# A change to a kernel

A Trainium2 kernel in raw Bass. Each change is traced through the code before it is run; then its result is given, and at the end why.

## The inputs

From the reference program:

~~~python
kernel_name = 'mk_recurrent_d1_jaxref_r8_11203b'
_drawn_inputs = setup_inputs
def setup_inputs(seed: int=0):
    np.random.seed(seed)
    _w = jnp.asarray
    def _L0_attn_setup():
        import jax, jax.numpy as jnp
        import numpy as np
        B, S, E, H = (2, 256, 512, 32)
        D = E // H
        ROPE_BASE = 10000.0
        MASK_VAL = -66504.0
        def _rope(x, cos, sin):
            x1, x2 = jnp.split(x, 2, axis=-1)
            return jnp.concatenate([x1 * cos - x2 * sin, x2 * cos + x1 * sin], axis=-1)
        key = jax.random.key(seed)
        k1, k2, k3, k4, k5 = jax.random.split(key, 5)
        return {'hidden_states': jax.random.normal(k1, (B, S, E), dtype=jnp.float32), 'qkv_w': jax.random.normal(k2, (E, 3 * E), dtype=jnp.float32) * 0.02, 'qkv_b': jax.random.normal(k3, (3 * E,), dtype=jnp.float32) * 0.02, 'out_w': jax.random.normal(k4, (E, E), dtype=jnp.float32) * 0.02, 'out_b': jax.random.normal(k5, (E,), dtype=jnp.float32) * 0.02}
    _L0_attn_in = _L0_attn_setup()
    def _L0_ffn_setup():
        import jax, jax.numpy as jnp
        import numpy as np
        LORA_SCALE = 16.0 / jnp.sqrt(16.0)
        TOP_K = 2
        key = jax.random.key(seed)
        k1, k2, k3, k4 = jax.random.split(key, 4)
        B_, S, D, O, E, R = (4, 256, 512, 512, 4, 16)
        x = jax.random.normal(k1, (B_, S, D), dtype=jnp.float32)
        router_w = jax.random.normal(k2, (E, D), dtype=jnp.float32) * 0.02
        A = jax.random.normal(k3, (E, R, D), dtype=jnp.float32) * 0.02
        B = jax.random.normal(k4, (O,), dtype=jnp.float32)
        B = jax.random.normal(k4, (E, O, R), dtype=jnp.float32) * 0.02
        return {'x': x, 'router_w': router_w, 'A': A, 'B': B}
    _L0_ffn_in = _L0_ffn_setup()
    _d = {'L0_attn_hidden_states': _L0_attn_in['hidden_states'], 'L0_attn_qkv_w': _L0_attn_in['qkv_w'], 'L0_attn_qkv_b': _L0_attn_in['qkv_b'], 'L0_attn_out_w': _L0_attn_in['out_w'], 'L0_attn_out_b': _L0_attn_in['out_b'], 'L0_ffn_router_w': _L0_ffn_in['router_w'], 'L0_ffn_A': _L0_ffn_in['A'], 'L0_ffn_B': _L0_ffn_in['B']}
    _x0 = _d['L0_attn_hidden_states']
    _d['L0_attn_hidden_states'] = jax.random.normal(jax.random.fold_in(jax.random.key(seed), 1), (4, 256, 512), dtype=_x0.dtype)
    del _x0
    return _d
def setup_inputs(seed=0):
    import zlib
    import numpy as np
    out = dict(_drawn_inputs(seed))
    spreads = {}
    factors = {'L0_attn_qkv_w': 8.0,
     'L0_attn_qkv_b': 8.0,
     'L0_attn_out_w': 8.0,
     'L0_attn_out_b': 33.827,
     'L0_ffn_router_w': 8.0,
     'L0_ffn_A': 8.0,
     'L0_ffn_B': 8.0}
    for name, (base, spread) in spreads.items():
        noise = np.random.default_rng([zlib.crc32(name.encode()), seed]).standard_normal(out[name].shape)
        drawn = base * np.exp(spread * noise) if base else spread * noise
        out[name] = jnp.asarray(drawn.astype(out[name].dtype))
    for name, factor in factors.items():
        out[name] = (out[name] * factor).astype(out[name].dtype)
    return out
~~~

## The kernel

This version passes the check below. Parts that the changes do not touch are left out, as marked.

~~~python
from contextlib import ExitStack
import concourse.bass as bass
from concourse import mybir
from concourse.alu_op_type import AluOpType as ALU
F32 = mybir.dt.float32
F32R = mybir.dt.float32r
BF16 = mybir.dt.bfloat16
ACT = mybir.ActivationFunctionType
AX = mybir.AxisListType
P = 128
# ... lines 11 to 75 stand in the diff
    H, D = 32, 16
    HALF = D // 2
    NE, R = 4, 16
    ER = NE * R
    NT = S // P
    KC = E // P
    NU = H // 4
    NG = NU // 2
    SCALE = 1.0 / D ** 0.5
    LORA_SCALE = 16.0 / 16.0 ** 0.5
    EPS = 1e-5
    WC = w_all.shape[1]
    VCUT = 18
    COLS = [(0, E), (E, 2 * E), (2 * E, 2 * E + VCUT * D), (2 * E + VCUT * D, WC)]
    MID = (H - VCUT) * D
    MASK_ID = 163.0
# ... lines 92 to 103 stand in the diff
        def psum(name):
            return ctx.enter_context(nc.psum_tensor(name, [P, 512], F32))
        def sem(name):
            return ctx.enter_context(nc.semaphore(name))
        xs = sb("xs", [P, NB * NT, E])
        xn = sb("xn", [P, NT, E])
        ctx_n = xn
        x_hi = sb("x_hi", [P, NT, KC, P], F32R)
        x_lo = sb("x_lo", [P, NT, KC, P], F32R)
        w_hi = sb("w_hi", [P, KC, WC], F32R)
        w_lo = sb("w_lo", [P, KC, WC], F32R)
        wo_hi = sb("wo_hi", [P, KC, E], F32R)
        wo_lo = sb("wo_lo", [P, KC, E], F32R)
        bias_rows = sb("bias_rows", [2, WC + E], F32R)
        ones_rows = sb("ones_rows", [2, P], F32R)
        minus_row = sb("minus_row", [2, 1])
        expert_out = sb("expert_out", [ER, E])
# ... lines 121 to 126 left out
        stack = sb("stack", [P, 2, H, S], BF16)
        v_ones = sb("v_ones", [P, 2, NT, H, D + 1])
        probs = sb("probs", [P, 6, 512])
        o_t = sb("o_t", [P, NU, S])
        ctx_hi = sb("ctx_hi", [P, KC, P], F32R)
        ctx_lo = sb("ctx_lo", [P, KC, P], F32R)
        fin = sb("fin", [P, 2, E])
        ident = sb("ident", [P, P])
        ident_b = sb("ident_b", [P, P], BF16)
        mask_id = sb("mask_id", [P, P], BF16)
        tri_row = sb("tri_row", [P, P], BF16)
        tri_col = sb("tri_col", [P, P], BF16)
# ... lines 139 to 141 left out
        ln_rs = sb("ln_rs", [P, NT, 1])
        neg_half = sb("neg_half", [P, NT, 1])
        mx = sb("mx", [P, 2, NT, 8])
# ... lines 145 to 151 stand in the diff
        g_eq = sb("g_eq", [P, NT, NE, NE])
        g_rank = sb("g_rank", [P, NT, NE])
        g_max = sb("g_max", [P, NT, 1])
# ... lines 155 to 157 left out
        gm_t = sb("gm_t", [ER, S])
        w_raw = stack[:, :, :, :].rearrange("p a h s -> p (a h s)").bitcast(F32)
        wo_raw = probs[:, :, :].rearrange("p a n -> p (a n)")[:, 0:KC * E].rearrange("p (k n) -> p k n", k=KC)
        bias_raw = qk_rot[0:2, :, :, :].rearrange("p a b n -> p (a b n)")
        bias_hi = o_t[0:2, :, :].rearrange("p a n -> p (a n)")
        w_at, at = [], 0
        for c0, c1 in ((0, E), (E, 2 * E), (2 * E, WC)):
            w_at.append((c0, c1, w_raw[:, at:at + KC * (c1 - c0)].rearrange("p (k n) -> p k n", k=KC)))
# ... lines 166 to 173 stand in the diff
        ident_ready, masks_ready, v_ones_ready = sem("ident_ready"), sem("masks_ready"), sem("v_ones_ready")
        stack_ones = sem("stack_ones")
        w_hi_done, w_lo_done = sem("w_hi_done"), sem("w_lo_done")
        bias_step = sem("bias_step")
        dve_step = sem("dve_step")
# ... lines 179 to 186 stand in the diff
        row_full, row_max = sem("row_full"), sem("row_max")
        mp_ready, m_copied = sem("mp_ready"), sem("m_copied")
        m_in = [sem("m_in0"), sem("m_in1")]
        t_full, exp_done = sem("t_full"), sem("exp_done")
        o_full, o_copied = sem("o_full"), sem("o_copied")
        o_zeroed = sem("o_zeroed")
        ch_ready = sem("ch_ready")
        gate_dl, gate_exp, gm_ready = sem("gate_dl"), sem("gate_exp"), sem("gm_ready")
# ... lines 195 to 211 stand in the diff
            x_v = x.rearrange("b (t p) e -> b p t e", p=P)
            w_v = w_all.rearrange("(k p) n -> p k n", p=P)
            sp.dma_start(xs[:, 0:NT, :], x_v[0]).then_inc(x_in[0], 16)
            for i, (c0, c1, raw) in enumerate(w_at):
                sp.dma_start(raw, w_v[:, :, c0:c1]).then_inc(w_in[i], 16)
# ... lines 217 to 219 left out
            for b in range(1, NB):
                sp.dma_start(xs[:, b * NT:(b + 1) * NT, :], x_v[b]).then_inc(x_in[b], 16)
            for step in ORDER:
                kind = step[0]
                if kind == "stack":
                    _, b, u = step
# ... lines 226 to 228 left out
                    if b:
                        sp.wait_ge(t_full, 3 * (NU * (b - 1) + u + 1))
# ... lines 231 to 238 stand in the diff
            for q in stored:
                sp.wait_ge(q, 16 * (NB * NT // 2))
        @block.gpsimd
        def _(pool):
            n = [0]
            def link(ins):
                n[0] += 1
                ins.then_inc(pool_step, 1)
                pool.wait_ge(pool_step, n[0])
            def masked(tile, value, op, step, mult):
                link(pool.memset(tile[:, :], value))
                return pool.affine_select(out=tile[:, :], in_=tile[:, :], compare_op=op, fill=0.0, base=0,
                                          pattern=[[step, tile.shape[1]]], channel_multiplier=mult)
            link(pool.memset(neg_half[:, :, :], -0.5))
            masked(ident, 1.0, ALU.is_equal, -1, 1).then_inc(ident_ready, 1)
            pool.memset(ones_rows[:, :].bitcast(F32), 1.0).then_inc(bias_step, 1)
            link(pool.memset(minus_row[:, :], -1.0))
            pool.affine_select(out=minus_row[:, :], in_=minus_row[:, :], compare_op=ALU.is_gt, fill=0.0, base=0,
                               pattern=[[1, 1]], channel_multiplier=1).then_inc(bias_step, 1)
            masked(ident_b, 1.0, ALU.is_equal, -1, 1).then_inc(masks_ready, 1)
            masked(mask_id, MASK_ID, ALU.is_equal, -1, 1).then_inc(masks_ready, 1)
            masked(tri_row, MASK_TRI, ALU.is_gt, -1, 1).then_inc(masks_ready, 1)
            masked(tri_col, MASK_TRI, ALU.is_gt, 1, -1).then_inc(masks_ready, 1)
            pool.memset(v_ones[:, :, :, :, D:D + 1].rearrange("p a t h d -> p (a t h) d"), 1.0).then_inc(v_ones_ready, 1)
            for step in ORDER:
                kind = step[0]
                if kind == "ln_stats":
# ... lines 266 to 283 stand in the diff
        @block.scalar
        def _(act):
# ... lines 286 to 289 left out
            def weights_hi(i):
                c0, c1, raw = w_at[i]
                act.wait_ge(w_in[i], 16)
                nc.scalar.activation(w_hi[:, :, c0:c1], raw, ACT.Copy).then_inc(w_hi_done, 1)
            weights_hi(0)
            act.wait_ge(bias_in, 32)
# ... lines 296 to 302 stand in the diff
                    nc.scalar.activation(wo_hi[:, :, :], wo_raw, ACT.Copy).then_inc(w_hi_done, 1)
                if kind == "xt":
# ... lines 305 to 311 stand in the diff
                    _, b, t, w = step
                    wait_misc_full(act, step)
                    if b and nth[step] % 4 == 0:
                        for u in range(NU):
                            act.wait_ge(stack_in[u], 96 * b)
# ... lines 317 to 324 stand in the diff
                    elif b == 0:
                        act.wait_ge(v_ones_ready, 1)
                    h0, h1 = (0, VCUT) if c == 2 else (VCUT, H)
                    cols = (h1 - h0) * D
                    if c == 3:
                        nc.scalar.activation(ar[:, b % 2, t, :], misc(step)[:, cols:cols + ER + NE],
                                             ACT.Copy).then_inc(ar_v_ready, 1)
                    nc.scalar.activation(v_ones[:, b % 2, t, h0:h1, 0:D],
                                         misc(step)[:, 0:cols].rearrange("p (h d) -> p h d", d=D),
                                         ACT.Copy).then_inc(misc_freed(step), 1)
                if kind == "mt":
                    s = step[1]
                    b, g = s // NG, s % NG
# ... lines 338 to 340 left out
                    nc.scalar.activation(m_rows[:, s % 2, :], misc(step)[0:24, 0:P].bitcast(BF16),
                                         ACT.Copy).then_inc(misc_freed(step), 1)
                    wait_misc_read(act, step)
                    if b:
# ... lines 345 to 360 stand in the diff
                    act.wait_ge(o_full, U + 1)
                    if b:
# ... lines 363 to 375 stand in the diff
                    b = step[1]
                    act.wait_ge(gate_dl, b + 1)
                    nc.scalar.activation(g_exp[:, :, :], g_exp[:, :, :], ACT.Exp).then_inc(gate_exp, 1)
                if kind == "delta":
                    _, b, t = step
# ... lines 381 to 384 left out
                    nc.scalar.activation(fin[:, f % 2, :], misc(step)[:, :], ACT.Tanh,
                                         scale=0.5).then_inc(tanh_done, 1)
        @block.vector
        def _(dve):
            n = [0]
            def link(ins):
                n[0] += 1
                ins.then_inc(dve_step, 1)
                dve.wait_ge(dve_step, n[0])
            def weights_lo(i):
                c0, c1, raw = w_at[i]
                dve.wait_ge(w_hi_done, i + 1)
                dve.tensor_tensor(w_lo[:, :, c0:c1], raw, w_hi[:, :, c0:c1].bitcast(F32),
                                  ALU.subtract).then_inc(w_lo_done, 1)
            link(dve.memset(before[:, :, :], 0.0))
            for e in range(1, NE):
# ... lines 401 to 412 stand in the diff
                        last = dve.scalar_tensor_tensor(bias_rows[:, o:o + c1 - c0], bias_hi[:, c0:c1],
                                                        minus_row[:, 0:1], bias_raw[:, c0:c1], ALU.mult, ALU.add)
                    last.then_inc(bias_step, 1)
                    weights_lo(1)
# ... lines 417 to 423 stand in the diff
                if kind == "ln_stats":
                    b = step[1]
# ... lines 426 to 428 left out
                    link(last)
                    for t in range(NT):
                        dve.bn_aggr(ln_mv[:, t, :], ln_st[:, t, :]).then_inc(stats_ready, 1)
                if kind == "ln_apply":
# ... lines 433 to 437 left out
                if kind == "xt":
                    _, b, t = step
# ... lines 440 to 447 stand in the diff
                        dve.wait_ge(rope_done, r - 1)
                    q = misc(step)[:, :].rearrange("p (h d) -> p h d", d=D)
                    dve.tensor_tensor(qk_rot[:, t, w, :].rearrange("p (h d) -> p h d", d=D), q,
                                      cos_t[:, t:t + 1, :].broadcast_to([P, H, D]), ALU.mult)
                    dve.tensor_tensor(
                        rope_sin_part[:, r % 2, :].rearrange("p (h a d) -> p h a d", a=2, d=HALF),
                        misc(step)[:, :].rearrange("p (h a d) -> p h a d", a=2, d=HALF)[:, :, ::-1, :],
                        sin_t[:, t, :].rearrange("p (a d) -> p a d", a=2).unsqueeze(1).broadcast_to([P, H, 2, HALF]),
                        ALU.mult).then_inc(misc_freed(step), 1)
                if kind == "qkt":
                    _, b, t, w = step
                    r = nth[step]
# ... lines 460 to 464 left out
                    dve.tensor_tensor(rest, misc(step)[:, :].rearrange("p (g n) -> p g n", g=4), pw[:, 0, :, :],
                                      ALU.subtract).then_inc(misc_freed(step), 1)
                    wait_misc_read(dve, step)
# ... lines 468 to 486 stand in the diff
                    if s >= 2:
                        wait_misc_full(dve, ("mt", s - 2))
                    m, mp = mx[:, s % 2, :, :], m_parts[:, s % 2, :, :, :]
                    link(dve.tensor_scalar(mp[:, :, 0, :], m, -1.0, None, ALU.mult))
                    link(dve.scalar_tensor_tensor(m_rest[:, :, :], m, -1.0, mp[:, :, 0, :], ALU.mult, ALU.subtract))
                    link(dve.tensor_copy(mp[:, :, 1, :], m_rest[:, :, :]))
                    dve.tensor_tensor(mp[:, :, 2, :], m_rest[:, :, :], mp[:, :, 1, :],
                                      ALU.subtract).then_inc(mp_ready, 1)
                if kind == "otok":
# ... lines 496 to 505 stand in the diff
                    dve.wait_ge(ch_ready, nth[step] + 1)
                    dve.tensor_tensor(ctx_lo[:, :, :], misc(step)[:, :].rearrange("p (k n) -> p k n", k=KC),
                                      ctx_hi[:, :, :].bitcast(F32), ALU.subtract).then_inc(misc_freed(step), 1)
                if kind == "gate_a":
# ... lines 510 to 512 left out
                    for t in range(NT):
                        of_j = lg[:, t:t + 1, :].broadcast_to([P, NE, NE])
                        of_e = lg[:, t, :].unsqueeze(2).broadcast_to([P, NE, NE])
                        dve.tensor_tensor(g_gt[:, t, :, :], of_j, of_e, ALU.is_gt)
                        last = dve.tensor_tensor(g_eq[:, t, :, :], of_j, of_e, ALU.is_equal)
                    link(last)
                    for t in range(NT):
                        last = dve.tensor_tensor(g_eq[:, t, :, :], g_eq[:, t, :, :], before[:, :, :], ALU.mult)
                    link(last)
# ... lines 522 to 526 left out
                if kind == "gate_b":
# ... lines 528 to 531 left out
                    link(dve.tensor_reduce(g_sum[:, :, :], g_exp[:, :, :], AX.X, ALU.add))
                    link(dve.reciprocal(g_sum[:, :, :], g_sum[:, :, :]))
                    link(dve.scalar_tensor_tensor(g_exp[:, :, :], g_exp[:, :, :], LORA_SCALE,
                                                  g_sum[:, :, :].broadcast_to([P, NT, NE]), ALU.mult, ALU.mult))
                    for t in range(NT):
                        last = dve.tensor_tensor(gm[:, t, :].rearrange("p (e r) -> p e r", r=R),
                                                 ar[:, b % 2, t, 0:ER].rearrange("p (e r) -> p e r", r=R),
                                                 g_exp[:, t, :].unsqueeze(2).broadcast_to([P, NE, R]), ALU.mult)
                    last.then_inc(gm_ready, 1)
                if kind == "gmt":
                    wait_misc_full(dve, step)
                    dve.tensor_copy(gm_t[:, :], misc(step)[0:ER, 0:S]).then_inc(misc_freed(step), 1)
                if kind == "delta":
                    _, b, t = step
                    f = NT * b + t
# ... lines 547 to 554 stand in the diff
                    dve.scalar_tensor_tensor(fin[:, f % 2, :], fin[:, f % 2, :], 0.5, misc(step)[:, :], ALU.mult,
# ... lines 556 to 571 stand in the diff
                    if b == 0 and t == 0:
                        pe.wait_ge(ident_ready, 1)
# ... lines 574 to 645 stand in the diff
                    pe.wait_ge(exp_done, 3 * U + 3)
# ... lines 647 to 664 stand in the diff
                if kind == "otok":
                    _, b, half, t = step
                    pe.wait_ge(o_copied, NU * b + 4 * half + 4)
# ... lines 668 to 674 stand in the diff
                        wait_misc_read(pe, ("otok", b, half, t))
# ... lines 676 to 701 stand in the diff
    import concourse.bacc as bacc
    from concourse.bass_utils import run_bass_kernel_spmd
    x = np.ascontiguousarray(L0_attn_hidden_states)
    NB, S, E = x.shape
    H, D = 32, 16
    w_all = np.concatenate([L0_attn_qkv_w, np.transpose(L0_ffn_A.reshape(-1, E)), np.transpose(L0_ffn_router_w)], axis=1)
    bias = np.concatenate([L0_attn_qkv_b, L0_attn_out_b])[None, :]
    w_out = L0_attn_out_w.reshape(4, 8, D, E).transpose(1, 0, 2, 3).reshape(E, E)
    experts_b = np.transpose(L0_ffn_B, (0, 2, 1)).reshape(-1, E)
    half = D // 2
    inv_freq = (1.0 / np.float32(10000.0) ** (np.arange(half, dtype=np.float32) / np.float32(half))).astype(np.float32)
    ang = np.arange(S, dtype=np.float32)[:, None] * inv_freq[None, :]
# ... lines 714 to 725 left out
~~~

## The check

Each version is built for the chip and then run in the instruction-level simulator with its race detector on. The run must end, and the outputs must be finite and agree with the reference within bounds. A version can fail by a data race, a semaphore race, a deadlock, NaN or inf, wrong values, a read of memory that it has not written, or a refusal by the build. The simulator fills memory that was never written with NaN and refuses most reads of bytes that still belong to an earlier tile.

## Change 1, to the kernel above

~~~diff
--- before.py
+++ after.py
@@ -11,65 +11,71 @@
 MASK = -66504.0
 def plan(NB, NU):
     NG = NU // 2
-    order = [("ln_stats", 0), ("ln_apply", 0), ("xt", 0, 0), ("xt", 0, 1)]
-    order += [("proj", 0, t, w) for w in range(2) for t in range(2)]
-    order += [("qkt", 0, t, w) for w in range(2) for t in range(2)]
-    order += [("stack", 0, u) for u in range(NU)]
-    order += [("proj", 0, t, c) for t in range(2) for c in (2, 3)]
+    COST = {"row": 4, "tt": 4, "pv": 9, "mt": 1, "xt": 4, "proj": 7, "qkt": 4, "otok": 4, "ctxt": 4, "gmt": 2,
+            "delta": 9, "wo": 7}
+    def proj(b, t, c):
+        return [("proj", b, t, c, k) for k in range(4)]
+    def wo(b, t):
+        return [("wo", b, t, k) for k in range(4)]
+    def attention(s):
+        rows = [("row", 6 * s + i) for i in range(6)] if s < NB * NG else [None] * 6
+        cols = [("tt", 6 * (s - 1) + i) for i in range(6)] if 1 <= s <= NB * NG else [None] * 6
+        A = 2 * s - 2
+        pvs = [[("pv", U), ("ov", U)] if 0 <= U < NB * NU else [] for U in (A - 1, A)]
+        split, mt = ([("msplit", s)], [("mt", s)]) if s < NB * NG else ([], [])
+        r, c = [[x] if x else [] for x in rows], [[x] if x else [] for x in cols]
+        return (r[0] + c[0] + r[1] + c[1] + r[2] + c[2] + r[3] + pvs[0] + r[4] + c[3] + r[5] + c[4] + split + c[5]
+                + mt + pvs[1])
     def fill(b, g):
         n, last, out = b + 1, b - 1, []
-        if g == 0:
+        if g == 0 and n < NB:
+            out += [("ln_stats", n), ("ln_apply", n), ("xt", n, 0), ("xt", n, 1)]
+            out += proj(n, 0, 0) + proj(n, 1, 0) + proj(n, 0, 1)
+        if g == 0 and 0 < b < NB:
+            out += [("stack", b, NU - 2), ("stack", b, NU - 1)]
+        if g == 1:
             if n < NB:
-                out += [("ln_stats", n), ("ln_apply", n), ("xt", n, 0), ("xt", n, 1)]
-                out += [("proj", n, 0, 0), ("proj", n, 1, 0), ("proj", n, 0, 1)]
-            if 0 < b < NB:
-                out += [("stack", b, NU - 2), ("stack", b, NU - 1)]
-        if g == 1:
+                out += proj(n, 1, 1)
             if last >= 0:
                 out += [("otok", last, h, t) for h in range(2) for t in range(2)]
-                out += [("gate_a", last)]
             if n < NB:
-                out += [("proj", n, 1, 1)]
-                out += [("qkt", n, t, w) for w in range(2) for t in range(2)]
-                out += [("stack", n, 0), ("stack", n, 1), ("proj", n, 0, 2)]
-            if last >= 0:
-                out += [("gate_b", last), ("gmt", last)]
+                for w in range(2):
+                    for t in range(2):
+                        out += [("qkt", n, t, w)]
+                out += [("stack", n, 0), ("stack", n, 1)] + proj(n, 0, 2)
         if g == 2:
             if last >= 0:
-                out += [("ctxt", last, 0), ("delta", last, 0), ("wo", last, 0)]
+                out += [("ctxt", last, 0), ("delta", last, 0)]
             if n < NB:
-                out += [("proj", n, 0, 3), ("proj", n, 1, 2), ("stack", n, 2), ("stack", n, 3)]
+                out += proj(n, 0, 3)
+            if last >= 0:
+                out += wo(last, 0)
+            if n < NB:
+                out += proj(n, 1, 2) + [("stack", n, 2), ("stack", n, 3)]
         if g == 3:
             if last >= 0:
-                out += [("ctxt", last, 1), ("delta", last, 1), ("wo", last, 1)]
+                out += [("ctxt", last, 1), ("delta", last, 1)]
             if n < NB:
-                out += [("proj", n, 1, 3), ("stack", n, 4), ("stack", n, 5)]
+                out += proj(n, 1, 3) + [("stack", n, 4), ("stack", n, 5)]
+            if last >= 0:
+                out += wo(last, 1)
+            if b < NB:
+                out += [("gate_a", b), ("gate_b", b), ("gmt", b)]
         return out
+    order = [("ln_stats", 0), ("ln_apply", 0), ("xt", 0, 0), ("xt", 0, 1)]
+    order += proj(0, 0, 0) + proj(0, 1, 0) + proj(0, 0, 1) + [("qkt", 0, 0, 0)] + proj(0, 1, 1)
+    order += [("qkt", 0, 1, 0), ("qkt", 0, 0, 1), ("qkt", 0, 1, 1)]
+    order += [("stack", 0, u) for u in range(NU)]
+    order += proj(0, 0, 2) + proj(0, 1, 2) + proj(0, 0, 3) + proj(0, 1, 3)
     for s in range(NB * NG + NG):
-        b, g = s // NG, s % NG
-        main = []
-        if s < NB * NG:
-            main += [("row", 2 * s)]
-        if 1 <= s <= NB * NG:
-            main += [("tt", 2 * s - 2)]
-        if s < NB * NG:
-            main += [("row", 2 * s + 1)]
-        if 1 <= s <= NB * NG:
-            main += [("pv", 2 * s - 2), ("tt", 2 * s - 1), ("ov", 2 * s - 2), ("pv", 2 * s - 1)]
-        if s < NB * NG:
-            main += [("msplit", s)]
-        if 1 <= s <= NB * NG:
-            main += [("ov", 2 * s - 1)]
-        if s < NB * NG:
-            main += [("mt", s)]
-        more = fill(b, g)
-        done = 0
-        for i, m in enumerate(main):
-            order.append(m)
-            upto = len(more) * (i + 1) // len(main)
-            order += more[done:upto]
-            done = upto
-        order += more[done:]
+        lists = [attention(s), fill(s // NG, s % NG)]
+        whole = [max(1, sum(COST.get(x[0], 0) for x in part)) for part in lists]
+        done = [0, 0]
+        while lists[0] or lists[1]:
+            i = 0 if lists[0] and (not lists[1] or done[0] * whole[1] <= done[1] * whole[0]) else 1
+            step = lists[i].pop(0)
+            done[i] += COST.get(step[0], 0)
+            order.append(step)
     return order
 def bass_attention_times_silu_lora(nc, x, w_all, bias, w_out, experts_b, rope_cos, rope_sin, out):
     NB, S, E = x.shape
@@ -92,12 +98,16 @@
     MASK_TRI = MASK / SCALE / MASK_ID
     assert NT == 2 and WC == 3 * E + ER + NE and MASK_TRI == -1632.0
     ORDER = plan(NB, NU)
-    nth, seen, misc_no = {}, {}, {}
+    nth, seen, misc_no, banked = {}, {}, {}, 0
     for step in ORDER:
         nth[step] = seen.get(step[0], 0)
         seen[step[0]] = nth[step] + 1
-        if step[0] in ("xt", "proj", "qkt", "otok", "ctxt", "gmt", "delta", "wo", "mt"):
-            misc_no[step] = len(misc_no)
+        first = step[0] not in ("proj", "wo") or step[-1] == 0
+        if step[0] in ("xt", "proj", "qkt", "otok", "ctxt", "gmt", "delta", "wo", "mt") and first:
+            misc_no[step] = banked
+            banked += 1
+        elif not first:
+            misc_no[step] = misc_no[step[:-1] + (0,)]
     with ExitStack() as ctx:
         def sb(name, shape, dt=F32):
             return ctx.enter_context(nc.sbuf_tensor(name, shape, dt))
@@ -145,7 +155,8 @@
         m_parts = sb("m_parts", [P, 2, NT, 3, 8], BF16)
         m_rest = sb("m_rest", [P, NT, 8])
         m_rows = sb("m_rows", [24, 2, S], BF16)
-        rsum = sb("rsum", [P, 2, 16])
+        NMISC = 3
+        rsum = sb("rsum", [P, NMISC, 16])
         ar = sb("ar", [P, 2, NT, ER + NE])
         before = sb("before", [P, NE, NE])
         g_gt = sb("g_gt", [P, NT, NE, NE])
@@ -166,8 +177,8 @@
             at += KC * (c1 - c0)
         row_bank = [psum("row_bank0"), psum("row_bank1")]
         t_bank = [psum("t_bank0"), psum("t_bank1")]
-        o_bank = [psum("o_bank0"), psum("o_bank1")]
-        misc_bank = [psum("misc_bank0"), psum("misc_bank1")]
+        o_bank = psum("o_bank")
+        misc_bank = [psum(f"misc_bank{i}") for i in range(NMISC)]
         x_in = [sem(f"x_in{b}") for b in range(NB)]
         w_in = [sem(f"w_in{i}") for i in range(3)]
         wo_in, bias_in, eb_in, rope_in = sem("wo_in"), sem("bias_in"), sem("eb_in"), sem("rope_in")
@@ -179,8 +190,8 @@
         pool_step = sem("pool_step")
         stats_ready, rstd_ready, xn_ready = sem("stats_ready"), sem("rstd_ready"), sem("xn_ready")
         xh_ready, ar_v_ready = sem("xh_ready"), sem("ar_v_ready")
-        misc_full = sem("misc_full")
-        misc_free = [sem("misc_free0"), sem("misc_free1")]
+        misc_full = [sem(f"misc_full{i}") for i in range(NMISC)]
+        misc_free = [sem(f"misc_free{i}") for i in range(NMISC)]
         rope_done = sem("rope_done")
         qh_ready, parts_ready = sem("qh_ready"), sem("parts_ready")
         stack_in = [sem(f"stack_in{u}") for u in range(NU)]
@@ -195,17 +206,17 @@
         tanh_done, out_ready = sem("tanh_done"), sem("out_ready")
         stored = [sem("stored0"), sem("stored1")]
         def misc(step):
-            return misc_bank[misc_no[step] % 2]
+            return misc_bank[misc_no[step] % NMISC]
         def misc_freed(step):
-            return misc_free[misc_no[step] % 2]
+            return misc_free[misc_no[step] % NMISC]
         def wait_misc_full(eng, step):
-            eng.wait_ge(misc_full, misc_no[step] + 1)
+            eng.wait_ge(misc_full[misc_no[step] % NMISC], misc_no[step] // NMISC + 1)
         def wait_misc_free(eng, step):
-            if misc_no[step] >= 2:
-                eng.wait_ge(misc_freed(step), misc_no[step] // 2)
+            if misc_no[step] >= NMISC:
+                eng.wait_ge(misc_freed(step), misc_no[step] // NMISC)
         def wait_misc_read(eng, step):
-            eng.wait_ge(misc_freed(step), misc_no[step] // 2 + 1)
-        rope_no = {step: i for i, step in enumerate(s for s in ORDER if s[0] == "proj" and s[3] < 2)}
+            eng.wait_ge(misc_freed(step), misc_no[step] // NMISC + 1)
+        rope_no = {step: i for i, step in enumerate(s for s in ORDER if s[0] == "proj" and s[3] < 2 and s[4] == KC - 1)}
         block = ctx.enter_context(nc.Block())
         @block.sync
         def _(sp):
@@ -231,8 +242,8 @@
                     for slot, (qp, kp) in enumerate(((0, 0), (0, 1), (0, 2), (1, 0), (1, 1), (2, 0))):
                         sp.dma_start(stack[D * slot:D * (slot + 1), :, 4 * u:4 * u + 4, :],
                                      parts[D * u:D * (u + 1), qp:4 + kp:3 + kp - qp, :, :]).then_inc(stack_in[u], 16)
-                if kind == "wo":
-                    _, b, t = step
+                if kind == "wo" and step[3] == KC - 1:
+                    _, b, t, k = step
                     f = NT * b + t
                     sp.wait_ge(out_ready, f + 1)
                     sp.dma_start(out[b, t * P:(t + 1) * P, :], fin[:, f % 2, :]).then_inc(stored[f % 2], 16)
@@ -266,18 +277,18 @@
                     pool.wait_ge(stats_ready, NT * (nth[step] + 1))
                     link(pool.tensor_scalar(ln_ve[:, :, :], ln_mv[:, :, 1:2], EPS, None, ALU.add))
                     pool.tensor_tensor(ln_rs[:, :, :], ln_ve[:, :, :], neg_half[:, :, :], ALU.pow).then_inc(rstd_ready, 1)
-                if step == ("proj", 0, 0, 0):
+                if step == ("proj", 0, 0, 0, 0):
                     pool.wait_ge(w_lo_done, 3)
                     pool.memset(stack[96:128, 1, :, :], 1.0).then_inc(stack_ones, 1)
                     pool.wait_ge(stack_ones, 1)
-                if kind == "proj" and step[3] < 2:
-                    _, b, t, w = step
+                if kind == "proj" and step[3] < 2 and step[4] == KC - 1:
+                    _, b, t, w, k = step
                     r = rope_no[step]
                     wait_misc_read(pool, step)
                     pool.tensor_tensor(qk_rot[:, t, w, :], qk_rot[:, t, w, :], rope_sin_part[:, r % 2, :],
                                        ALU.add).then_inc(rope_done, 1)
-                if kind == "wo":
-                    _, b, t = step
+                if kind == "wo" and step[3] == KC - 1:
+                    _, b, t, k = step
                     f = NT * b + t
                     wait_misc_read(pool, step)
                     pool.tensor_tensor(fin[:, f % 2, :], fin[:, f % 2, :], xs[:, f, :], ALU.add).then_inc(out_ready, 1)
@@ -296,7 +307,7 @@
             nc.scalar.activation(bias_hi.bitcast(F32R), bias_raw, ACT.Copy).then_inc(bias_step, 1)
             for step in ORDER:
                 kind = step[0]
-                if step == ("proj", 0, 0, 0):
+                if step == ("proj", 0, 0, 0, 0):
                     weights_hi(1)
                     weights_hi(2)
                     act.wait_ge(wo_in, 16)
@@ -305,7 +316,7 @@
                     _, b, t = step
                     wait_misc_full(act, step)
                     if b:
-                        wait_misc_full(act, ("proj", b - 1, t, 3))
+                        wait_misc_full(act, ("proj", b - 1, t, 3, 0))
                     nc.scalar.activation(x_hi[:, t, :, :], misc(step)[:, :].rearrange("p (k n) -> p k n", k=KC),
                                          ACT.Copy).then_inc(xh_ready, 1)
                 if kind == "qkt":
@@ -317,8 +328,8 @@
                     nc.scalar.activation(parts[:, 3 * w, :, t * P:(t + 1) * P],
                                          misc(step)[:, :].rearrange("p (g n) -> p g n", g=4),
                                          ACT.Copy).then_inc(qh_ready, 1)
-                if kind == "proj" and step[3] >= 2:
-                    _, b, t, c = step
+                if kind == "proj" and step[3] >= 2 and step[4] == KC - 1:
+                    _, b, t, c, k = step
                     wait_misc_full(act, step)
                     if b >= 2:
                         act.wait_ge(o_full, NU * (b - 1))
@@ -345,16 +356,15 @@
                         act.wait_ge(t_full, 3 * (NU * (b - 1) + 2 * g + 2))
                     act.dma_start(stack[96:99, 0, 8 * g:8 * g + 8, :], m_rows[:, s % 2, :]).then_inc(m_in[s % 2], 16)
                 if kind == "tt":
-                    U = step[1]
-                    for i in range(3):
-                        n = 3 * U + i
-                        act.wait_ge(t_full, n + 1)
-                        if U >= 2 and i == 0:
-                            act.wait_ge(o_full, U - 1)
-                        if U == 0 and i == 0:
-                            act.wait_ge(w_lo_done, 4)
-                        nc.scalar.activation(probs[:, n % 6, :], t_bank[n % 2][:, :], ACT.Exp,
-                                             scale=SCALE).then_inc(exp_done, 1)
+                    n = step[1]
+                    U = n // 3
+                    act.wait_ge(t_full, n + 1)
+                    if U >= 2 and n % 3 == 0:
+                        act.wait_ge(o_full, U - 1)
+                    if n == 0:
+                        act.wait_ge(w_lo_done, 4)
+                    nc.scalar.activation(probs[:, n % 6, :], t_bank[n % 2][:, :], ACT.Exp,
+                                         scale=SCALE).then_inc(exp_done, 1)
                 if kind == "ov":
                     U = step[1]
                     b, u = U // NU, U % NU
@@ -363,13 +373,13 @@
                         wait_misc_full(act, ("otok", b - 1, u // 4, 1))
                     elif u == 0:
                         act.wait_ge(bias_step, 4)
-                    nc.scalar.activation(o_t[:, u, :], o_bank[U % 2][:, 0:S], ACT.Copy).then_inc(o_copied, 1)
+                    nc.scalar.activation(o_t[:, u, :], o_bank[:, 0:S], ACT.Copy).then_inc(o_copied, 1)
                 if kind == "ctxt":
                     _, b, t = step
                     wait_misc_full(act, step)
                     f = NT * b + t
                     if f:
-                        wait_misc_full(act, ("wo", (f - 1) // NT, (f - 1) % NT))
+                        wait_misc_full(act, ("wo", (f - 1) // NT, (f - 1) % NT, 0))
                     nc.scalar.activation(ctx_hi[:, :, :], misc(step)[:, :].rearrange("p (k n) -> p k n", k=KC),
                                          ACT.Copy).then_inc(ch_ready, 1)
                 if kind == "gate_a":
@@ -401,12 +411,10 @@
                 last = dve.memset(before[:, e, 0:e], 1.0)
             link(last)
             link(dve.memset(bias_rows[:, :].bitcast(F32), 0.0))
-            for bank in o_bank:
-                last = dve.memset(bank[:, 0:S], 0.0)
-            last.then_inc(o_zeroed, 1)
+            dve.memset(o_bank[:, 0:S], 0.0).then_inc(o_zeroed, 1)
             for step in ORDER:
                 kind = step[0]
-                if step == ("proj", 0, 0, 0):
+                if step == ("proj", 0, 0, 0, 0):
                     weights_lo(0)
                     dve.wait_ge(bias_step, 3)
                     for o, c0, c1 in ((0, 0, 3 * E), (WC, 3 * E, 4 * E)):
@@ -417,7 +425,7 @@
                     weights_lo(2)
                     dve.wait_ge(rope_in, 32)
                     dve.wait_ge(bias_step, 4)
-                if step == ("proj", 0, 0, 2):
+                if step == ("proj", 0, 0, 2, 0):
                     dve.wait_ge(w_hi_done, 4)
                     dve.tensor_tensor(wo_lo[:, :, :], wo_raw, wo_hi[:, :, :].bitcast(F32),
                                       ALU.subtract).then_inc(w_lo_done, 1)
@@ -440,8 +448,8 @@
                     dve.wait_ge(xh_ready, nth[step] + 1)
                     dve.tensor_tensor(x_lo[:, t, :, :], misc(step)[:, :].rearrange("p (k n) -> p k n", k=KC),
                                       x_hi[:, t, :, :].bitcast(F32), ALU.subtract).then_inc(misc_freed(step), 1)
-                if kind == "proj" and step[3] < 2:
-                    _, b, t, w = step
+                if kind == "proj" and step[3] < 2 and step[4] == KC - 1:
+                    _, b, t, w, k = step
                     r = rope_no[step]
                     wait_misc_full(dve, step)
                     if r >= 2:
@@ -468,19 +476,13 @@
                     link(dve.tensor_copy(pw[:, 1, :, :], rest))
                     dve.tensor_tensor(pw[:, 2, :, :], rest, pw[:, 1, :, :], ALU.subtract).then_inc(parts_ready, 1)
                 if kind == "row":
-                    U = step[1]
-                    s, o = U // 2, 4 * (U % 2)
-                    m = mx[:, s % 2, :, :]
-                    for i in range(3):
-                        n_ = 3 * U + i
-                        dve.wait_ge(row_full, n_ + 1)
-                        bank = row_bank[n_ % 2][:, :]
-                        if i == 0:
-                            dve.tensor_reduce(m[:, 0, o:o + 4], bank.rearrange("p (h n) -> p h n", h=4), AX.X,
-                                              ALU.max).then_inc(row_max, 1)
-                        else:
-                            dve.tensor_reduce(m[:, 1, o + 2 * i - 2:o + 2 * i], bank.rearrange("p (h n) -> p h n", h=2),
-                                              AX.X, ALU.max).then_inc(row_max, 1)
+                    n_ = step[1]
+                    U, i = n_ // 3, n_ % 3
+                    m, o = mx[:, U // 2 % 2, :, :], 4 * (U % 2)
+                    t, h0, h1 = (0, o, o + 4) if i == 0 else (1, o + 2 * i - 2, o + 2 * i)
+                    dve.wait_ge(row_full, n_ + 1)
+                    dve.tensor_reduce(m[:, t, h0:h1], row_bank[n_ % 2][:, :].rearrange("p (h n) -> p h n", h=h1 - h0),
+                                      AX.X, ALU.max).then_inc(row_max, 1)
                 if kind == "msplit":
                     s = step[1]
                     dve.wait_ge(row_max, 6 * (s + 1))
@@ -496,10 +498,10 @@
                     _, b, half, t = step
                     wait_misc_full(dve, step)
                     o = misc(step)[:, :].rearrange("p (h d) -> p h d", d=2 * D)
-                    link(dve.reciprocal(rsum[:, misc_no[step] % 2, :].rearrange("p (h d) -> p h d", d=1), o[:, :, D:D + 1]))
+                    link(dve.reciprocal(rsum[:, misc_no[step] % NMISC, :].rearrange("p (h d) -> p h d", d=1), o[:, :, D:D + 1]))
                     dve.tensor_tensor(
                         ctx_n[:, t, half * 256:(half + 1) * 256].rearrange("p (h d) -> p h d", d=D), o[:, :, 0:D],
-                        rsum[:, misc_no[step] % 2, :].rearrange("p (h d) -> p h d", d=1).broadcast_to([P, 16, D]),
+                        rsum[:, misc_no[step] % NMISC, :].rearrange("p (h d) -> p h d", d=1).broadcast_to([P, 16, D]),
                         ALU.mult).then_inc(misc_freed(step), 1)
                 if kind == "ctxt":
                     _, b, t = step
@@ -547,8 +549,8 @@
                     dve.wait_ge(tanh_done, f + 1)
                     dve.scalar_tensor_tensor(fin[:, f % 2, :], fin[:, f % 2, :], 1.0, misc(step)[:, :], ALU.add,
                                              ALU.mult).then_inc(misc_freed(step), 1)
-                if kind == "wo":
-                    _, b, t = step
+                if kind == "wo" and step[3] == KC - 1:
+                    _, b, t, k = step
                     f = NT * b + t
                     wait_misc_full(dve, step)
                     wait_misc_read(dve, ("delta", b, t))
@@ -556,16 +558,18 @@
                                              ALU.mult).then_inc(misc_freed(step), 1)
         @block.tensor
         def _(pe):
-            def three_passes(bank, cols, hi, lo, rhs_hi, rhs_lo, bias_at):
-                for k in range(KC):
-                    for a, w in ((hi, rhs_hi), (hi, rhs_lo), (lo, rhs_hi)):
-                        pe.matmul(bank[:, 0:cols], a[:, k, :], w[:, k, :], start=(k == 0 and a is hi and w is rhs_hi),
-                                  stop=False)
-                return pe.matmul(bank[:, 0:cols], ones_rows[:, :], bias_rows[:, bias_at:bias_at + cols],
-                                 start=False, stop=True)
+            def three_passes(step, k, cols, hi, lo, rhs_hi, rhs_lo, bias_at):
+                bank = misc(step)[:, 0:cols]
+                pe.matmul(bank, hi, rhs_hi, start=(k == 0), stop=False)
+                pe.matmul(bank, hi, rhs_lo, start=False, stop=False)
+                last = pe.matmul(bank, lo, rhs_hi, start=False, stop=False)
+                if k == KC - 1:
+                    last = pe.matmul(bank, ones_rows[:, :], bias_rows[:, bias_at:bias_at + cols], start=False,
+                                     stop=True)
+                    last.then_inc(misc_full[misc_no[step] % NMISC], 1)
             for step in ORDER:
                 kind = step[0]
-                if step in misc_no:
+                if step in misc_no and (kind not in ("proj", "wo") or step[-1] == 0):
                     wait_misc_free(pe, step)
                 if kind == "xt":
                     _, b, t = step
@@ -574,72 +578,70 @@
                     pe.wait_ge(xn_ready, nth[step] + 1)
                     for k in range(KC):
                         last = pe.transpose(misc(step)[:, k * P:(k + 1) * P], xn[:, t, k * P:(k + 1) * P], ident[:, :])
-                    last.then_inc(misc_full, 1)
+                    last.then_inc(misc_full[misc_no[step] % NMISC], 1)
                 if kind == "proj":
-                    _, b, t, c = step
-                    wait_misc_read(pe, ("xt", b, t))
-                    if b == 0:
+                    _, b, t, c, k = step
+                    if k == 0:
+                        wait_misc_read(pe, ("xt", b, t))
+                    if b == 0 and k == 0:
                         pe.wait_ge(w_lo_done, min(c, 2) + 1)
                         pe.wait_ge(bias_step, 4)
                     c0, c1 = COLS[c]
-                    three_passes(misc(step), c1 - c0, x_hi[:, t, :, :], x_lo[:, t, :, :], w_hi[:, :, c0:c1],
-                                 w_lo[:, :, c0:c1], c0).then_inc(misc_full, 1)
+                    three_passes(step, k, c1 - c0, x_hi[:, t, k, :], x_lo[:, t, k, :], w_hi[:, k, c0:c1],
+                                 w_lo[:, k, c0:c1], c0)
                 if kind == "qkt":
                     _, b, t, w = step
-                    pe.wait_ge(rope_done, rope_no[("proj", b, t, w)] + 1)
+                    pe.wait_ge(rope_done, rope_no[("proj", b, t, w, KC - 1)] + 1)
                     for g in range(4):
                         last = pe.transpose(misc(step)[:, g * P:(g + 1) * P], qk_rot[:, t, w, g * P:(g + 1) * P],
                                             ident[:, :])
-                    last.then_inc(misc_full, 1)
+                    last.then_inc(misc_full[misc_no[step] % NMISC], 1)
                 if kind == "row":
-                    U = step[1]
+                    n = step[1]
+                    U, i = n // 3, n % 3
                     b, u = U // NU, U % NU
                     pe.wait_ge(stack_in[u], 96 * (b + 1))
-                    if U == 0:
+                    if n == 0:
                         pe.wait_ge(masks_ready, 4)
-                    for i in range(3):
-                        n = 3 * U + i
-                        if n >= 2:
-                            pe.wait_ge(row_max, n - 1)
-                        heads = range(4) if i == 0 else range(2 * i - 2, 2 * i)
-                        t = 0 if i == 0 else 1
-                        bank = row_bank[n % 2][:, :].rearrange("p (h n) -> p h n", h=len(heads))
-                        width = 512 // len(heads)
-                        pe.matmul(bank[:, :, t * P:(t + 1) * P], tri_row[:, :],
-                                  mask_id[:, :].unsqueeze(1).broadcast_to([P, len(heads), P]), start=True, stop=False,
-                                  skip_group_check=True)
-                        for j, h in enumerate(heads):
-                            last = pe.matmul(bank[:, j, :], stack[0:96, 0, 4 * u + h, t * P:(t + 1) * P],
-                                             stack[0:96, 1, 4 * u + h, 0:width], start=False, stop=True,
-                                             skip_group_check=True)
-                        last.then_inc(row_full, 1)
+                    if n >= 2:
+                        pe.wait_ge(row_max, n - 1)
+                    heads = range(4) if i == 0 else range(2 * i - 2, 2 * i)
+                    t = 0 if i == 0 else 1
+                    bank = row_bank[n % 2][:, :].rearrange("p (h n) -> p h n", h=len(heads))
+                    width = 512 // len(heads)
+                    pe.matmul(bank[:, :, t * P:(t + 1) * P], tri_row[:, :],
+                              mask_id[:, :].unsqueeze(1).broadcast_to([P, len(heads), P]), start=True, stop=False,
+                              skip_group_check=True)
+                    for j, h in enumerate(heads):
+                        last = pe.matmul(bank[:, j, :], stack[0:96, 0, 4 * u + h, t * P:(t + 1) * P],
+                                         stack[0:96, 1, 4 * u + h, 0:width], start=False, stop=True,
+                                         skip_group_check=True)
+                    last.then_inc(row_full, 1)
                 if kind == "mt":
                     s = step[1]
                     pe.wait_ge(mp_ready, s + 1)
                     for t in range(NT):
                         last = pe.transpose(misc(step)[0:24, t * 64:(t + 1) * 64].bitcast(BF16),
                                             m_parts[:, s % 2, t, :, :].rearrange("p a h -> p (a h)"), ident_b[:, :])
-                    last.then_inc(misc_full, 1)
+                    last.then_inc(misc_full[misc_no[step] % NMISC], 1)
                 if kind == "tt":
-                    U = step[1]
-                    b, u = U // NU, U % NU
-                    s = U // 2
+                    n = step[1]
+                    U, i = n // 3, n % 3
+                    b, u, s = U // NU, U % NU, U // 2
                     pe.wait_ge(m_in[s % 2], 16 * (s // 2 + 1))
-                    for i in range(3):
-                        n = 3 * U + i
-                        if n >= 2:
-                            pe.wait_ge(exp_done, n - 1)
-                        heads = range(4) if i == 2 else range(2 * i, 2 * i + 2)
-                        kb, q0 = (1, P) if i == 2 else (0, 0)
-                        bank = t_bank[n % 2][:, :].rearrange("p (h n) -> p h n", h=len(heads))
-                        pe.matmul(bank[:, :, 0:P], tri_col[:, :],
-                                  mask_id[:, :].unsqueeze(1).broadcast_to([P, len(heads), P]), start=True, stop=False,
-                                  skip_group_check=True)
-                        for j, h in enumerate(heads):
-                            last = pe.matmul(bank[:, j, :], stack[0:99, 1, 4 * u + h, kb * P:(kb + 1) * P],
-                                             stack[0:99, 0, 4 * u + h, q0:S], start=False, stop=True,
-                                             skip_group_check=True)
-                        last.then_inc(t_full, 1)
+                    if n >= 2:
+                        pe.wait_ge(exp_done, n - 1)
+                    heads = range(4) if i == 2 else range(2 * i, 2 * i + 2)
+                    kb, q0 = (1, P) if i == 2 else (0, 0)
+                    bank = t_bank[n % 2][:, :].rearrange("p (h n) -> p h n", h=len(heads))
+                    pe.matmul(bank[:, :, 0:P], tri_col[:, :],
+                              mask_id[:, :].unsqueeze(1).broadcast_to([P, len(heads), P]), start=True, stop=False,
+                              skip_group_check=True)
+                    for j, h in enumerate(heads):
+                        last = pe.matmul(bank[:, j, :], stack[0:99, 1, 4 * u + h, kb * P:(kb + 1) * P],
+                                         stack[0:99, 0, 4 * u + h, q0:S], start=False, stop=True,
+                                         skip_group_check=True)
+                    last.then_inc(t_full, 1)
                 if kind == "pv":
                     U = step[1]
                     b, u = U // NU, U % NU
@@ -647,18 +649,17 @@
                     if u == 0:
                         for t in range(NT):
                             for c in (2, 3):
-                                wait_misc_read(pe, ("proj", b, t, c))
+                                wait_misc_read(pe, ("proj", b, t, c, KC - 1))
                     if U == 0:
                         pe.wait_ge(o_zeroed, 1)
-                    if U >= 2:
-                        pe.wait_ge(o_copied, U - 1)
-                    ob = o_bank[U % 2]
+                    else:
+                        pe.wait_ge(o_copied, U)
                     for kb in range(2):
                         for h in range(4):
                             n = 3 * U + (2 if kb else h // 2)
                             width = S - kb * P
                             at = h * width if kb else (h % 2) * width
-                            last = pe.matmul(ob[32 * h:32 * h + D + 1, kb * P:S], v_ones[:, b % 2, kb, 8 * h + u, :],
+                            last = pe.matmul(o_bank[32 * h:32 * h + D + 1, kb * P:S], v_ones[:, b % 2, kb, 8 * h + u, :],
                                              probs[:, n % 6, at:at + width], start=(kb == 0), stop=(kb == 1),
                                              skip_group_check=True)
                     last.then_inc(o_full, 1)
@@ -668,7 +669,7 @@
                     for j in range(4):
                         last = pe.transpose(misc(step)[:, j * P:(j + 1) * P],
                                             o_t[:, 4 * half + j, t * P:(t + 1) * P], ident[:, :])
-                    last.then_inc(misc_full, 1)
+                    last.then_inc(misc_full[misc_no[step] % NMISC], 1)
                 if kind == "ctxt":
                     _, b, t = step
                     for half in range(2):
@@ -676,26 +677,26 @@
                     for k in range(KC):
                         last = pe.transpose(misc(step)[:, k * P:(k + 1) * P], ctx_n[:, t, k * P:(k + 1) * P],
                                             ident[:, :])
-                    last.then_inc(misc_full, 1)
+                    last.then_inc(misc_full[misc_no[step] % NMISC], 1)
                 if kind == "gmt":
                     b = step[1]
                     pe.wait_ge(gm_ready, b + 1)
                     for t in range(NT):
                         last = pe.transpose(misc(step)[0:ER, t * P:(t + 1) * P], gm[:, t, :], ident[:, :])
-                    last.then_inc(misc_full, 1)
+                    last.then_inc(misc_full[misc_no[step] % NMISC], 1)
                 if kind == "delta":
                     _, b, t = step
                     wait_misc_read(pe, ("gmt", b))
                     if b == 0:
                         pe.wait_ge(eb_in, 16)
                     pe.matmul(misc(step)[:, :], gm_t[:, t * P:(t + 1) * P], expert_out[:, :], start=True,
-                              stop=True).then_inc(misc_full, 1)
+                              stop=True).then_inc(misc_full[misc_no[step] % NMISC], 1)
                 if kind == "wo":
-                    _, b, t = step
+                    _, b, t, k = step
                     wait_misc_read(pe, ("ctxt", b, t))
                     if b == 0:
                         pe.wait_ge(w_lo_done, 4)
-                    three_passes(misc(step), E, ctx_hi, ctx_lo, wo_hi, wo_lo, WC).then_inc(misc_full, 1)
+                    three_passes(step, k, E, ctx_hi[:, k, :], ctx_lo[:, k, :], wo_hi[:, k, :], wo_lo[:, k, :], WC)
 def kernel(L0_attn_hidden_states, L0_attn_qkv_w, L0_attn_qkv_b, L0_attn_out_w, L0_attn_out_b, L0_ffn_router_w,
            L0_ffn_A, L0_ffn_B):
     import numpy as np
~~~

### Trace

1. The hunks in order.
- `plan` is rewritten. `proj` and `wo` become four steps by `k`, and `row` and `tt` become single steps. `attention(s)` and `fill(b, g)` are merged by `COST`. `gate_a`, `gate_b` and `gmt` move to g = 3 of their own batch.
- `misc_no` is given once per bank use, shared by the four `k` steps.
- `rsum` grows to `NMISC = 3`. `o_bank` becomes one bank, `misc_bank` three, and `misc_full` becomes one semaphore per bank.
- The helpers use modulo 3, and `rope_no` takes only k = 3.
- The sync, pool, scalar and vector consumers of `proj` and `wo` act at k = 3. The set-up hooks move to k = 0.
- `row` and `tt` bodies lose their inner loop. `ov` and `pv` use the single `o_bank`.
- `three_passes` issues one `k`, with the bias row and the increment at the last.

2. Bank total: `row_bank` 2, `t_bank` 2, `o_bank` 1, `misc_bank` 3 make 8 banks of [128, 512] fp32. That is exactly the PSUM, so it fits.

3. Do the `misc` counts agree? Number n uses bank n % 3. It waits `misc_freed >= n // 3` when n >= 3, and its readers wait `misc_full[n % 3] >= n // 3 + 1`. For n = 0 the values are none and 1; for n = 3, 1 and 2; for n = 7 on bank 1, 2 and 3. Each use increments `misc_full` once, for `proj` and `wo` only inside `if k == KC - 1`. Each use frees once: for c = 3 the `ar` copy increments `ar_v_ready` and only the `v_ones` copy increments `misc_freed`. While a `proj` is open, only `mt` can take another number from the attention list, and it gets a different bank. The counts close.

4. Does accumulation survive the split? `start=(k == 0)` falls on the first hi × hi pass only, and the bias matmul has `stop=True`. An interposed `row` or `mt` matmul writes another bank, so its flag clear leaves this bank's bits alone, since the Trainium skill's page on PSUM limits the clear to the output's own bank and quadrants. It closes.

5. Is the single `o_bank` ordered? `pv` for U > 0 waits `o_copied >= U`, met when `ov` U-1 has copied, and `ov` waits `o_full >= U + 1`. For U = 1 the values are 1 and 2; for U = 31, 31 and 32. The four heads sit at partitions 0, 32, 64 and 96, separate quadrants, so each `start=(kb == 0)` clears only its own. The rows a head does not write were zeroed once by the memset behind `o_zeroed`. It closes.

6. `row` and `tt` keep n = 3U + i: `row` waits `row_max >= n - 1` from n = 2 and `tt` waits `exp_done >= n - 1`, alternating two banks. `msplit` waits `row_max >= 6(s + 1)` and follows r[5] of the same s. The probability slots n % 6 are guarded by `o_full >= U - 1` at n % 3 == 0 for U >= 2, which is `pv` U-2 complete. It closes.

7. Where does `pv` sit relative to `otok`? In `attention(s)`, `A = 2 * s - 2` and the pairs are U = A-1 and A. At s = 5 (b = 1, g = 1) the first pair is `pv` 7, `ov` 7, after r0 c0 r1 c1 r2 c2 r3, and the second is U = 8. U = 7 is the last unit of batch 0, since NU = 8.

8. `fill(1, 1)` has n = 2 < NB = 4 and last = 0. It is four `proj(2,1,1)` steps, then `otok` (0,0,0), (0,0,1), (0,1,0), (0,1,1), four `qkt`, two `stack`, and four `proj(2,0,2)`. PE's `otok` waits `pe.wait_ge(o_copied, NU * b + 4 * half + 4)`: 4 for half 0, 8 for half 1. A count of 8 needs `ov` 7. Can the merge put half 1 before `pv` 7?

9. Whole costs: attention 24 + 24 + 18 + 1 = 67; fill 28 + 16 + 16 + 28 = 88 (`stack`, `ov` and `msplit` cost 0). Attention goes next when done0 × 88 <= done1 × 67.
- r0 → done0 4: 352 > 0, proj, done1 7 (469).
- c0 → 8: 704 > 469, proj, 14 (938).
- r1 → 12: 1056 > 938, proj, 21 (1407).
- c1 → 16: 1408 > 1407, proj, 28 (1876).
- r2 → 20: 1760, so c2 → 24: 2112 > 1876, `otok` (0,0,0), 32 (2144).
- r3 → 28: 2464 > 2144, `otok` (0,0,1), 36 (2412).
- 2464 > 2412, so `otok` (0,1,0) is taken, 40 (2680).
- Only now is 2464 <= 2680, and `pv` 7 is appended.

So `("otok", 0, 1, 0)` stands before `("pv", 7)` in `ORDER`.

10. Could `o_copied` reach 8 another way? Its only printed increment is the copy in `ov`, one per U. Before `pv` 7, units 0 to 6 have been issued: s = 4 gave U = 5 and 6. So the count stops at 7. `ov` 7 waits `o_full >= 8`, whose eighth increment is on the last matmul of `pv` 7. PE walks `ORDER` as one instruction stream, and its wait for 8 stands in front of `pv` 7. PE waits for ACT, ACT waits for PE. No other engine writes `o_full`.

11. Remaining places, briefly. At b = 3 the fill is only `otok`, cost 16. With done0 = 28, 28 × 16 = 448 and done1 = 8 gives 536 >= 448, so `pv` 31-8 = 23 precedes half 1 there; batch 1 (b = 2) repeats the fault of batch 0 with the same costs. `gate_a(b)` at g = 3 reads `ar` of the same batch, produced in the previous batch's fill, and `gmt` precedes `delta` by a whole batch; that ordering closes. Some lines of `gate_a` and `gate_b` are left out.

12. Weighing: bank counts, accumulation groups and the single `o_bank` are ordered by the quoted waits. The circular wait at s = 5 follows from static order alone, on every schedule, and nothing met earlier breaks on the printed lines. The forecast is that the run stops with PE waiting for `o_copied` 8 at 7.

Verdict before the run: it deadlocks (chance of passing: 3 in 100).

### Result

The version deadlocked.

~~~text
DeadlockException: Deadlock detected!
simulate(): machine quiescent with 29 timeline(s) still parked — deadlock:
  core 0 I-1332: parked on SemWait { wait: SyncWait { sync_type: semaphore, id: 125, ant_name: Some("misc_full0"), wait_mode: sem_ge_imm, wait_value: Some(15), wait_reg: None }, receive_overhead_ns: 7 }
  core 0 I-183: parked on SemWait { wait: SyncWait { sync_type: semaphore, id: 133, ant_name: Some("parts_ready"), wait_mode: sem_ge_imm, wait_value: Some(12), wait_reg: None }, receive_overhead_ns: 0 }
  core 0 I-2691: parked on SemWait { wait: SyncWait { sync_type: semaphore, id: 151, ant_name: Some("o_copied"), wait_mode: sem_ge_imm, wait_value: Some(8), wait_reg: None }, receive_overhead_ns: 29 }
[cut]
~~~

## Trying a fix

Step 10 already found this fault. I-2691, parked on `o_copied` at 8, is the wait of `("otok", 0, 1, 0)`. That step takes bank number 42, so `misc_full0` at 15 is the wait for its result. Half 1 has to follow `("ov", 7)`; the same guard must cover batch 1.

~~~diff
--- before.py
+++ after.py
@@ -74,4 +74,7 @@
         while lists[0] or lists[1]:
             i = 0 if lists[0] and (not lists[1] or done[0] * whole[1] <= done[1] * whole[0]) else 1
+            head = lists[i][0]
+            if head[0] == "otok" and ("ov", NU * head[1] + 4 * head[2] + 3) in lists[0]:
+                i = 0
             step = lists[i].pop(0)
             done[i] += COST.get(step[0], 0)
~~~

An `otok` is held while the `ov` that completes its count is still in the attention list, so `pv` 7 and `ov` 7 precede half 1; units 15, 23 and 31 follow the same rule. Neither waits for half 1, and `proj(2,0,2)` still follows. Bank numbers follow the new `ORDER` by themselves, and no space changes. The risk is a later fault in `gate_a` or `gate_b`, whose waits are partly left out; the printed waits there close. Chance of passing: 88 in 100.

The patched version passed the check.

The run confirms that the order now closes; the patched version was not run on a chip. The patch cures the fault and keeps the merge. It gives up placing half 1 by cost alone. "Half 1 has to follow `("ov", 7)`" is slightly too strict: half 1 must follow `("pv", 7)`, and `("ov", 7)` may come after half 1 if no ACT step ahead of it waits for PE work behind half 1. Holding half 1 for `("pv", 7)` alone would not do in this merge: the costs would then put `("qkt", 2, 0, 0)` before `("ov", 7)`, and ACT would wait there for a PE transpose that stands behind half 1. Moving half 1 later in `fill`, to the start of g = 2 ahead of `ctxt`, is another place to mend.

## Why change 1 failed

Each engine walks `ORDER` from front to back and takes its own part of each step, so a counted wait on PE closes only if the PE work that leads to the count stands before it. The rule comes from the code: one in-order PE stream and counted waits.

In the first kernel the `pv` of step s were `2 * s - 2` and `2 * s - 1`, so unit 7 was issued at s = 4, before this `otok`. Change 1 shifted it to s = 5. On a chip the same waits would hang (not run).

The trace in hindsight. The forecast was right, and by the real cause. Steps 8 to 10 decided it. Step 11 has a false phrase: "`gmt` precedes `delta` by a whole batch". `gmt` of batch b is at s = 4b + 3 and `delta` t = 0 at s = 4b + 6, three stages later; only t = 1 is four. Its "produced in the previous batch's fill" also fails for batch 0, whose c = 3 `proj` steps stand in the opening of `order`. The order still holds in both cases. Step 11 also rests partly on left-out `gate_a` and `gate_b` lines, as it says. The deadlock settles the ordering fault; the closed checks on banks and accumulation in steps 2 to 6 are supported by the patched version, which keeps those lines and passed.

To carry over. When a scheduling list is rebuilt by merging two streams, walk the merge by its costs and check that each step waiting on a count stands after the step, on the same in-order engine, that leads to that count. Check also that the engine which raises the count does not first wait for work that stands behind the waiting step.
